# A change to a kernel

A Trainium2 kernel in raw Bass. Each change is traced through the code before it is run; then its result is given, and at the end why.

## The inputs

From the reference program:

~~~python
kernel_name = 'mk_adaln_d1_jaxref_r8_50c447'
~~~

The reference program's inputs, by name, type and shape:

~~~text
L0_attn_x: float32 [8, 256, 128]
L0_attn_W_dq: float32 [32, 128]
L0_attn_W_uq: float32 [128, 32]
L0_attn_W_dkv: float32 [32, 128]
L0_attn_W_uk: float32 [128, 32]
L0_attn_W_uv: float32 [128, 32]
L0_attn_W_o: float32 [128, 128]
L0_ffn_router_w: float32 [128, 8]
L0_ffn_expert_bias: float32 [8]
L0_ffn_w1: float32 [8, 128, 128]
L0_ffn_w2: float32 [8, 128, 128]
L0_ffn_w3: float32 [8, 128, 128]
L0_ffn_sw1: float32 [128, 128]
L0_ffn_sw2: float32 [128, 128]
L0_ffn_sw3: float32 [128, 128]
L0_c: float32 [8, 128]
L0_wmod: float32 [128, 768]
~~~

## The kernel

This version passes the check below. Parts that the changes do not touch are left out, as marked.

~~~python
import concourse.bass as bass
import concourse.mybir as mybir
from contextlib import ExitStack
F32 = mybir.dt.float32
BF16 = mybir.dt.bfloat16
ALU = mybir.AluOpType
ACT = mybir.ActivationFunctionType
AX = mybir.AxisListType
B, T, C = 8, 256, 128
NH, HS = 16, 8
E, X = 8, 9
TI = T // 128
PARTS = 3
ROWS = PARTS * PARTS * HS
MROWS = ROWS + PARTS
SPAN = NH * T
RING = 4
UNITS = 12
GROUPS = NH // 4
# ... lines 20 to 31 stand in the diff
def wait(eng, sem, value):
    if not (isinstance(value, int) and value <= 0):
        eng.wait_ge(sem, value)
def alone(eng):
    eng.nop(nofuse=True)
def cols(b, width, start=0, n=None):
    return bass.ds(b * width + start, width if n is None else n)
# ... lines 39 to 52 stand in the diff
    with ctx:
        def sb(name, shape, dt=F32):
            return ctx.enter_context(nc.sbuf_tensor(name, shape, dt))
        def sem(name):
            return ctx.enter_context(nc.semaphore(name))
        qk_dram = nc.dram_tensor("qk_parts", (B, 2, PARTS, HS * NH, T), BF16, kind="Internal").ap()
        ident = sb("ident", [128, 128])
# ... lines 60 to 71 left out
        wm = sb("wm", [C, 6 * C])
        mod = sb("mod", [C, 4, B])
        gate_att = sb("gate_att", [128, B * C])
        gate_ffn = sb("gate_ffn", [128, B * C])
        router = sb("router", [C, E]); bias = sb("bias", [128, E])
        w_up = sb("w_up", [C, X, 2, C]); w_down = sb("w_down", [C, X, C])
        x_sb = sb("x_sb", [128, B * TI * C]); x2_sb = sb("x2_sb", [128, B * TI * C])
        v_sb = sb("v_sb", [128, B * TI * C])
# ... lines 80 to 85 left out
        xn = [sb(f"xn{n}", [128, TI, C]) for n in (1, 2)]
# ... lines 87 to 93 left out
        probs = sb("probs", [128, 6, 512])
        v_ones = sb("v_ones", [128, TI, NH, 32])
        yT = sb("yT", [128, 2, T])
        y_rec = sb("y_rec", [128, TI, 4]); y = sb("y", [128, TI, NH, HS])
        y_gated = sb("y_gated", [128, TI, C])
        r_max = sb("r_max", [128, TI]); r_in = sb("r_in", [128, TI, E]); r_exp = sb("r_exp", [128, TI, E])
        r_sum = sb("r_sum", [128, TI]); r_rec = sb("r_rec", [128, TI]); score = sb("score", [128, TI, E])
        biased = sb("biased", [128, TI, E]); above = sb("above", [128, TI, E, E])
        ahead = sb("ahead", [128, TI, E, E])
# ... lines 103 to 109 stand in the diff
        names = """ld_small ld_c ld_x ld_up ld_down ld_ones k_ident k_mask k_rest k_fill
            t_setup e_setup t_gate e_gate m_tanh m_sig m_silu m_wide gs_step ga_done
            ln1_stats ln1_mv ln1_ve ln1_rstd ln1_norm xT_ready hT_ready qk_ready part1 rest1 part2 part3
            v_ready v_saved qk_stored stacked s1_ready s1_max m_part1 m_rest1 m_part2 m_rest2 m_part3
            mT_ready mT_saved m_stacked
# ... lines 115 to 121 stand in the diff
        @block.sync
        def _(sp):
            for dst, src in ((wuq, W_uq), (wo, W_o), (wdq, W_dq), (wuk, W_uk), (wuv, W_uv), (wdkv, W_dkv)):
                sp.dma_start(dst[:], src).then_inc(S["ld_small"], DMA)
            sp.dma_start(w_up[:, 0:E, 0, :], w1.rearrange("e d h -> d e h")).then_inc(S["ld_up"], DMA)
            sp.dma_start(w_up[:, 0:E, 1, :], w3.rearrange("e d h -> d e h")).then_inc(S["ld_up"], DMA)
            sp.dma_start(w_up[:, E, 0, :], sw1).then_inc(S["ld_up"], DMA)
            sp.dma_start(w_up[:, E, 1, :], sw3).then_inc(S["ld_up"], DMA)
            sp.dma_start(w_down[:, 0:E, :], w2.rearrange("e h d -> h e d")).then_inc(S["ld_down"], DMA)
            sp.dma_start(w_down[:, E, :], sw2).then_inc(S["ld_down"], DMA)
# ... lines 132 to 140 stand in the diff
                    sp.wait_ge(S["qk_stored"], b * DMA + DMA)
                    wait(sp, S["s2_ready"], (b - RING + 1) * UNITS)
                    for i in range(PARTS):
                        src = qk_dram[bass.ds(b, 1), 0, i].rearrange("b (d h) t -> (b d) (h t)", d=HS)
                        sp.dma_start(q_stack[24 * i:24 * i + 24, ring(b)],
                                     src.unsqueeze(0).to_broadcast([PARTS, HS, SPAN])).then_inc(S["stacked"], DMA)
# ... lines 147 to 154 stand in the diff
            over_slots(sp, slot)
            sp.wait_ge(S["stored"], B * DMA)
        @block.gpsimd
        def _(pool):
            g = nc.gpsimd
            g.memset(ident[:], 0.0).then_inc(S["k_ident"], 1)
# ... lines 161 to 178 left out
            def inv_std(n, b):
                pool.wait_ge(S[f"ln{n}_mv"], at(b, 1))
                alone(pool)
                g.tensor_scalar(var_eps[n - 1][:], mean_var[n - 1][:, :, 1], EPS, None, ALU.add)\
                 .then_inc(S[f"ln{n}_ve"], 1)
                pool.wait_ge(S[f"ln{n}_ve"], at(b, 1))
                wait(pool, S[f"ln{n}_norm"], b)
                g.tensor_tensor(rstd[n - 1][:], var_eps[n - 1][:], neg_half[:], ALU.pow)\
                 .then_inc(S[f"ln{n}_rstd"], 1)
            def mask(b, u):
                pool.wait_ge(S["s2_exp"], at(b, UNITS, u))
                alone(pool)
                buf = probs[:, u % 6, :]
                v = buf.rearrange("k (h q) -> k h q", h=4) if u % 3 == 2 else \
                    buf.rearrange("k (h q) -> k h q", h=2)[:, :, 0:128]
# ... lines 194 to 227 stand in the diff
                        alone(pool)
                        g.tensor_scalar(mx_parts[:, 0], m, -1.0, None, ALU.mult).then_inc(S["m_part1"], 1)
# ... lines 230 to 237 left out
                         .then_inc(S["m_rest2"], 1)
                        pool.wait_ge(S["m_rest2"], at(b, 1))
# ... lines 240 to 247 stand in the diff
        def _(act):
            a = nc.scalar
            act.dma_start(c_sb[:], c).then_inc(S["ld_c"], DMA)
            act.dma_start(wm[:], wmod).then_inc(S["ld_c"], DMA)
            for n in range(4):
                k = B * TI // 4
                act.dma_start(x_sb[:, n * k * C:(n + 1) * k * C].rearrange("p (i c) -> p i c", c=C),
                              x.rearrange("b (i p) c -> p (b i) c", p=128)[:, n * k:(n + 1) * k, :])\
                   .then_inc(S["ld_x"], DMA)
            act.dma_start(router[:], router_w).then_inc(S["ld_c"], DMA)
            act.dma_start(bias[:], expert_bias.unsqueeze(0).to_broadcast([128, E])).then_inc(S["ld_c"], DMA)
            act.wait_ge(S["e_setup"], 1)
# ... lines 260 to 320 stand in the diff
                         .then_inc(S["mT_saved"], 1)
                        act.wait_ge(S["mT_saved"], at(b, 1))
                        act.dma_start(q_stack[ROWS:MROWS, ring(b)], mx_rows[:, :]).then_inc(S["m_stacked"], DMA)
# ... lines 324 to 326 left out
        def _(dve):
# ... lines 328 to 340 left out
            v.tensor_scalar(c_sig[:], c_tanh[:], 1.0, 0.5, ALU.add, ALU.mult).then_inc(S["m_sig"], 1)
            dve.wait_ge(S["m_sig"], 1)
            v.tensor_tensor(c_silu[:], c_sig[:], cT[:], ALU.mult).then_inc(S["m_silu"], 1)
# ... lines 344 to 346 left out
            v.tensor_copy(w_vT[:], bank[3][:, 128:256]).then_inc(S["e_setup"], 1)
            dve.wait_ge(S["m_silu"], 1)
            v.tensor_copy(c_wide[:], c_silu[:].unsqueeze(2).to_broadcast([C, B, C])).then_inc(S["m_wide"], 1)
            dve.wait_ge(S["t_setup"], 5)
# ... lines 351 to 358 stand in the diff
                    dve.wait_ge(S["t_gate"], n + 1)
                    wait(dve, S["ga_done"], n)
                    v.tensor_scalar(g_sign, bank[(3, 4, 5, 7)[n]][:], 0.0, 2.0 * f, ALU.is_ge, ALU.mult)
                    v.tensor_scalar(g_neg, bank[(3, 4, 5, 7)[n]][:], -1.0, None, ALU.mult)\
                     .then_inc(S["gs_step"], 1)
                    dve.wait_ge(S["gs_step"], 2 * n + 1)
                    v.scalar_tensor_tensor(g_abs, g_neg, 0.25, bank[(3, 4, 5, 7)[n]][:], ALU.max, ALU.max)\
                     .then_inc(S["gs_step"], 1)
                    dve.wait_ge(S["gs_step"], 2 * n + 2)
                    v.scalar_tensor_tensor(dst, g_sign, -f, g_abs, ALU.add, ALU.mult)\
                     .then_inc(S["ga_done"], 1)
            def ln_stats(n, b, src):
                wait(dve, S[f"ln{n}_norm"], b)
                alone(dve)
                for i in range(TI):
                    last = v.bn_stats(stats[n - 1][:, i], src[:, cols(b, TI * C, i * C, C)])
                last.then_inc(S[f"ln{n}_stats"], 1)
                dve.wait_ge(S[f"ln{n}_stats"], at(b, 1))
                alone(dve)
                for i in range(TI):
                    last = v.bn_aggr(mean_var[n - 1][:, i], stats[n - 1][:, i])
                last.then_inc(S[f"ln{n}_mv"], 1)
            def ln_norm(n, b, src, used):
                dve.wait_ge(S[f"ln{n}_rstd"], at(b, 1))
                wait(dve, S[used], b)
                for i in range(TI):
                    last = v.tensor_scalar(xn[n - 1][:, i], src[:, cols(b, TI * C, i * C, C)],
                                           mean_var[n - 1][:, i, 0:1], rstd[n - 1][:, i:i + 1],
                                           ALU.subtract, ALU.mult)
                last.then_inc(S[f"ln{n}_norm"], 1)
            def row_max(b, u):
                dve.wait_ge(S["s1_ready"], at(b, UNITS, u))
                if u == 0:
                    wait(dve, S["m_part3"], b)
                if u < 4:
                    dst, n = mx[:, 4 * u:4 * u + 4, 0], 4
                else:
                    dst, n = mx[:, 2 * (u - 4):2 * (u - 4) + 2, 1], 2
# ... lines 397 to 418 stand in the diff
                step("r_scored", b, v.tensor_tensor(score[:], r_exp[:],
                                                    r_rec[:].unsqueeze(2).to_broadcast([128, TI, E]), ALU.mult))
                step("r_biased", b, v.tensor_tensor(biased[:], score[:],
# ... lines 422 to 426 left out
                step("r_tied", b, v.tensor_tensor(equal[:], equal[:],
                                                  earlier[:].unsqueeze(1).to_broadcast([128, TI, E, E]), ALU.mult))
                step("r_counted", b, v.tensor_tensor(above[:], above[:], equal[:], ALU.add))
                step("r_ranked", b, v.tensor_reduce(rank[:], above[:], AX.X, ALU.add))
# ... lines 431 to 497 stand in the diff
                                        gate_ffn[:, cols(b, C)].unsqueeze(1).to_broadcast([128, TI, C]),
                                        ALU.mult).then_inc(S["f_gated"], 1)
                        dve.wait_ge(S["f_gated"], at(b, 1))
# ... lines 501 to 508 stand in the diff
            mm, tr = nc.tensor.matmul, nc.tensor.transpose
            pe.wait_ge(S["k_ident"], 4)
            pe.wait_ge(S["ld_small"], 6 * DMA)
            pe.wait_ge(S["ld_c"], 4 * DMA)
            tr(bank[0][:, 0:B], c_sb[:], ident[0:B, 0:B])
            tr(bank[0][0:32, 128:256], wuq[:], ident[:])
            tr(bank[0][:, 256:384], wo[:], ident[:]).then_inc(S["t_setup"], 1)
# ... lines 516 to 518 left out
            mm(bank[1][0:32, 256:384], wuv[:], woT[:], start=True, stop=True).then_inc(S["t_setup"], 1)
            pe.wait_ge(S["e_setup"], 2)
            mm(bank[2][0:32, 0:128], wuk[:], w_q[:], start=True, stop=True).then_inc(S["t_setup"], 1)
            pe.wait_ge(S["e_setup"], 3)
            mm(bank[3][:, 0:128], wdkv[:], k_effT[:], start=True, stop=True)
            mm(bank[3][:, 128:256], wdkv[:], v_eff[:], start=True, stop=True).then_inc(S["t_setup"], 1)
            pe.wait_ge(S["m_silu"], 1)
            for n, s in enumerate((0, 1, 3, 4)):
# ... lines 527 to 540 stand in the diff
                    pe.wait_ge(S["stacked"], b * 4 * DMA + 4 * DMA)
                if u < 4:
                    mm(P_MAX[:], ident_bf[:], causal[:].rearrange("p h k -> p (h k)"), start=True, stop=False,
                       skip_group_check=True)
                    for j in range(4):
                        h = 4 * u + j
                        last = mm(P_MAX[:, j * 128:j * 128 + 128], q_stack[0:ROWS, ring(b, h * T, 128)],
                                  k_stack[0:ROWS, ring(b, h * T, 128)], start=False, stop=(j == 3),
                                  skip_group_check=True)
                else:
                    mm(P_MAX[:].rearrange("p (h k) -> p h k", h=2)[:, :, 128:256], ident_bf[:], causal[:, 0:2, :],
                       start=True, stop=False, skip_group_check=True)
                    for j in range(2):
                        h = 2 * (u - 4) + j
                        last = mm(P_MAX[:, j * T:j * T + T], q_stack[0:ROWS, ring(b, h * T + 128, 128)],
                                  k_stack[0:ROWS, ring(b, h * T, T)], start=False, stop=(j == 1),
                                  skip_group_check=True)
                last.then_inc(S["s1_ready"], 1)
            def exp_unit(b, u):
# ... lines 560 to 565 stand in the diff
                        h = 4 * g + 2 * r + j
                        last = mm(P_EXP[u % 2][:, j * T:j * T + T], k_stack[:, ring(b, h * T, 128)],
                                  q_stack[:, ring(b, h * T, T)], start=True, stop=True)
                else:
                    for j in range(4):
                        h = 4 * g + j
                        last = mm(P_EXP[u % 2][:, j * 128:j * 128 + 128],
                                  k_stack[:, ring(b, h * T + 128, 128)],
                                  q_stack[:, ring(b, h * T + 128, 128)], start=True, stop=True)
                last.then_inc(S["s2_ready"], 1)
            def probs_v(b, g):
# ... lines 577 to 587 stand in the diff
                       unit[:, j * 128:j * 128 + 128], start=True, stop=False, skip_group_check=True)
                for j in range(4):
                    unit = probs[:, (3 * g + j // 2) % 6, :]
                    last = mm(P_BACK[32 * j:32 * j + 32, 0:T], v_ones[:, 0, 4 * g + j, :],
                              unit[:, (j % 2) * T:(j % 2) * T + T], start=False, stop=True,
# ... lines 593 to 702 stand in the diff
        'L0_ffn_router_w', 'L0_ffn_expert_bias', 'L0_ffn_w1', 'L0_ffn_w2', 'L0_ffn_w3', 'L0_ffn_sw1', 'L0_ffn_sw2',
        'L0_ffn_sw3', 'L0_c', 'L0_wmod']
def kernel(**inputs):
# ... lines 706 to 710 left out
    for name in _INS:
        a = np.ascontiguousarray(inputs[name])
        arrays[f"in_{name}"] = a
        args.append(nc.dram_tensor(f"in_{name}", a.shape, mybir.dt.from_np(a.dtype), kind="ExternalInput").ap())
# ... lines 715 to 717 left out
~~~

## The check

Each version is built for the chip and then run in the instruction-level simulator with its race detector on. The run must end, and the outputs must be finite and agree with the reference within bounds. A version can fail by a data race, a semaphore race, a deadlock, NaN or inf, wrong values, a read of memory that it has not written, or a refusal by the build. The simulator fills memory that was never written with NaN and refuses most reads of bytes that still belong to an earlier tile. The race detector takes semaphore waits and drains, with what follows from them, as order. Queue order serves between TensorE's matmuls and transposes, except in the row-tile case below; on another engine it does not order a compute instruction's write after an earlier compute instruction's read, whatever the distance. It also counts as data races, when nothing orders them, two engines on one PSUM bank and 32-partition quadrant, reads included; two matmuls from different row tiles of one tiling mode into one bank and quadrant; and two Pool instructions in which different Q7 cores both read or both write the same 16 partitions, the cores being counted from each operand's start partition. A wait on an engine's compute instruction covers its earlier compute instructions. Most reads of SBUF or PSUM bytes last written under another tensor's name are refused, padding included.

## Change 1, to the kernel above

~~~diff
--- before.py
+++ after.py
@@ -20,12 +20,20 @@
 SCALE = float(HS) ** -0.5
 EPS = 1e-5
 MASKED = -1.0e38
-STEPS = 15
-HEADS_IN = (2, 3, 5, 6)
-HEADS_OUT = (3, 4, 6, 7)
-UP = 3
-FIRST, LAST = -3, B
-STEADY = range(2, B - 3)
+STEPS = 12
+LN1, X_T, QK, V = 0, 2, 3, 4
+MAX = 8
+M_SPLIT, M_T = 20, 22
+EXP = 24
+PV, Y_T = EXP + 4, EXP + 5
+RES = Y_T + 10
+LN2, H_T, ROUTE = RES + 1, RES + 2, RES + 3
+GW = ROUTE + 2
+UP = GW + 1
+HID, DOWN = UP + 1, UP + 2
+OUT = DOWN + X
+SLOTS = B + OUT // STEPS
+STEADY = range(OUT // STEPS + 1, B)
 DMA = 16
 def at(b, per, k=0):
     return b * per + k + 1
@@ -39,14 +47,33 @@
 def ring(b, start=0, n=SPAN):
     return bass.ds((b % RING) * SPAN + start, n)
 def over_slots(eng, slot):
-    def stages(t):
-        return [0 <= t + d < B for d in (3, 2, 1, 0, -1)]
-    for t in range(FIRST, STEADY.start):
-        slot(t, *stages(t))
+    for t in range(0, STEADY.start):
+        slot(t)
     with eng.Fori(STEADY.start, STEADY.stop) as t:
-        slot(t, True, True, True, True, True)
-    for t in range(STEADY.stop, LAST + 1):
-        slot(t, *stages(t))
+        slot(t)
+    for t in range(STEADY.stop, SLOTS):
+        slot(t)
+def due(t, s, first, count=1, every=1):
+    for k in range(count):
+        slots, step = divmod(first + k * every, STEPS)
+        b = t - slots
+        if step == s and (not isinstance(b, int) or 0 <= b < B):
+            yield b, k
+def wait_turn(pe, turns, me, b):
+    order = list(turns)
+    step = turns[me][0]
+    found = []
+    for name, (at_step, sem, per, k) in turns.items():
+        before = step - at_step - (order.index(name) >= order.index(me))
+        back = before // STEPS
+        if isinstance(b, int):
+            back = min(back, B - 1 - b)
+            if b + back < 0:
+                continue
+        found.append((back * STEPS + at_step, order.index(name), back, sem, per, k))
+    if found:
+        _, _, back, sem, per, k = max(found)
+        pe.wait_ge(sem, at(b + back, per, k))
 def build(nc, x, W_dq, W_uq, W_dkv, W_uk, W_uv, W_o, router_w, expert_bias,
           w1, w2, w3, sw1, sw2, sw3, c, wmod, out):
     ctx = ExitStack()
@@ -103,7 +130,7 @@
         equal = sb("equal", [128, TI, E, E]); rank = sb("rank", [128, TI, E]); gates = sb("gates", [128, TI, E])
         gates_wide = sb("gates_wide", [128, E, T])
         g_sign, g_neg, g_abs = probs[:, 0, :], probs[:, 1, :], probs[:, 2, :]
-        g_tanh = sb("g_tanh", [128, 2, T]); act_g = sb("act_g", [128, 2, T]); hidden = sb("hidden", [128, 2, T])
+        g_tanh = sb("g_tanh", [128, 2, T]); h_gated = sb("h_gated", [C, 2, T]); act_g = sb("act_g", [128, 2, T]); hidden = sb("hidden", [128, 2, T])
         f_out = sb("f_out", [128, TI, C]); o_sb = sb("o_sb", [128, TI, C])
         bank = [ctx.enter_context(nc.psum_tensor(f"bank{i}", [128, 512], F32)) for i in range(8)]
         P_MAX, P_EXP, P_UP, P_ACC, P_FRONT, P_BACK = bank[0], bank[1:3], bank[3:5], bank[5], bank[6], bank[7]
@@ -115,7 +142,7 @@
             v_placed s2_ready s2_exp s2_masked pv_ready yT_saved ytr_ready y_recip y_norm y_gate x2_ready
             ln2_stats ln2_mv ln2_ve ln2_rstd ln2_norm h2x_ready h2T_ready r_ready r_maxed r_shifted r_exped
             r_summed r_inv r_score r_biased r_ahead r_above r_equal r_tied r_counted r_ranked r_scored gates_ready
-            gw_ready gw_saved up_ready tanhed silued gated hid_ready down_ready f_gated o_ready stored"""
+            gw_ready gw_saved up_ready tanhed silued hg_ready hid_ready down_ready f_gated o_ready stored"""
         S = {n: sem(n) for n in names.split()}
         block = ctx.enter_context(nc.Block())
         N_SETUP = 4
@@ -132,9 +159,8 @@
             sp.wait_ge(S["k_fill"], 1)
             for b in range(RING):
                 sp.dma_start(k_stack[ROWS:MROWS, b * SPAN:(b + 1) * SPAN], ones_rows[:, :]).then_inc(S["ld_ones"], DMA)
-            def slot(t, LN, A, Bs, Cs, D):
-                if A:
-                    b = t + 2
+            def slot(t):
+                for b, _ in due(t, V, V):
                     sp.wait_ge(S["part3"], at(b, 1))
                     sp.dma_start(qk_dram[bass.ds(b, 1)].rearrange("b s i r t -> r (b s i) t"),
                                  qk_parts[:].rearrange("r s i t -> r (s i) t")).then_inc(S["qk_stored"], DMA)
@@ -147,8 +173,7 @@
                     src = qk_dram[bass.ds(b, 1), 1].rearrange("b i (d h) t -> (b i d) (h t)", d=HS)
                     sp.dma_start(k_stack[0:ROWS, ring(b)],
                                  src.unsqueeze(0).to_broadcast([PARTS, PARTS * HS, SPAN])).then_inc(S["stacked"], DMA)
-                if D:
-                    b = t - 1
+                for b, _ in due(t, OUT % STEPS, OUT):
                     sp.wait_ge(S["o_ready"], at(b, 1))
                     sp.dma_start(out[bass.ds(b, 1)].rearrange("b (i p) c -> p (b i) c", p=128), o_sb[:, :, :])\
                       .then_inc(S["stored"], DMA)
@@ -194,34 +219,29 @@
                 g.affine_select(out=v, in_=v, compare_op=ALU.is_ge, fill=0.0, base=0,
                                 pattern=[[0, 4 if u % 3 == 2 else 2], [1, 128]], channel_multiplier=-1)\
                  .then_inc(S["s2_masked"], 1)
-            def slot(t, LN, A, Bs, Cs, D):
-                if Cs:
-                    pool.wait_ge(S["v_saved"], at(t, 1))
-                    wait(pool, S["pv_ready"], t * GROUPS)
-                    alone(pool)
-                    g.tensor_copy(v_ones[:, :, :, 0:HS],
-                                  v_sb[:, cols(t, TI * C)].rearrange("p (i h d) -> p i h d", i=TI, h=NH))\
-                     .then_inc(S["v_placed"], 1)
+            def slot(t):
                 for s in range(STEPS):
-                    if Cs and s < 6:
-                        mask(t, 2 * s)
-                    if D and 1 <= s - UP < X:
-                        b, n = t - 1, s - UP
-                        pool.wait_ge(S["silued"], at(b, X, n))
-                        pool.wait_ge(S["gw_saved"], at(b, 4, (n - 1) // 2))
-                        g.tensor_tensor(act_g[:, n % 2, :], act_g[:, n % 2, :], gates_wide[:, n - 1, :], ALU.mult)\
-                         .then_inc(S["gated"], 1)
-                    if Cs and s < 6:
-                        mask(t, 2 * s + 1)
-                    if LN and s == 10:
-                        inv_std(1, t + 3)
-                    if A and s == 3:
-                        b = t + 2
+                    for b, _ in due(t, s, PV - 2):
+                        pool.wait_ge(S["v_saved"], at(b, 1))
+                        wait(pool, S["pv_ready"], b * GROUPS)
+                        alone(pool)
+                        g.tensor_copy(v_ones[:, :, :, 0:HS],
+                                      v_sb[:, cols(b, TI * C)].rearrange("p (i h d) -> p i h d", i=TI, h=NH))\
+                         .then_inc(S["v_placed"], 1)
+                    for b, u in due(t, s, EXP, UNITS):
+                        mask(b, u)
+                    for b, k in due(t, s, UP, E):
+                        pool.wait_ge(S["gw_saved"], at(b, 4, k // 2))
+                        wait(pool, S["up_ready"], at(b, X, k - 1))
+                        g.tensor_tensor(h_gated[:, k % 2, :], h2T[:], gates_wide[:, k, :], ALU.mult)\
+                         .then_inc(S["hg_ready"], 1)
+                    for b, _ in due(t, s, LN1):
+                        inv_std(1, b)
+                    for b, _ in due(t, s, V):
                         pool.wait_ge(S["part2"], at(b, 1))
                         g.tensor_tensor(qk_parts[:, :, 2, :], qk_rest[:], qk_parts[:, :, 1, :], ALU.subtract)\
                          .then_inc(S["part3"], 1)
-                    if Bs and s == 7:
-                        b = t + 1
+                    for b, _ in due(t, s, M_SPLIT):
                         m = mx[:].rearrange("p h i -> p (h i)")
                         pool.wait_ge(S["s1_max"], at(b, UNITS, UNITS - 1))
                         wait(pool, S["mT_ready"], b)
@@ -240,8 +260,8 @@
                         alone(pool)
                         g.tensor_scalar(mx_parts[:, 2], mx_rest[:, 1], -1.0, None, ALU.mult)\
                          .then_inc(S["m_part3"], 1)
-                    if Cs and s == 8:
-                        inv_std(2, t)
+                    for b, _ in due(t, s, RES):
+                        inv_std(2, b)
             pool.wait_ge(S["ld_c"], 4 * DMA)
             over_slots(pool, slot)
         @block.scalar
@@ -260,61 +280,53 @@
             a.activation(c_tanh[:], cT[:], ACT.Tanh, scale=0.5).then_inc(S["m_tanh"], 1)
             def exps(b, u):
                 act.wait_ge(S["s2_ready"], at(b, UNITS, u))
+                if isinstance(b, int) and b == 0 and u == 0:
+                    act.wait_ge(S["ga_done"], 4)
                 wait(act, S["pv_ready"], at(b, GROUPS, (u - 6) // 3))
                 a.activation(probs[:, u % 6, :], P_EXP[u % 2][:], ACT.Exp, scale=SCALE).then_inc(S["s2_exp"], 1)
-            def slot(t, LN, A, Bs, Cs, D):
+            def slot(t):
                 for s in range(STEPS):
-                    if Cs and s < 6:
-                        exps(t, 2 * s)
-                    if D and s == 0:
-                        b = t - 1
-                        act.wait_ge(S["h2x_ready"], at(b, 1))
-                        wait(act, S["up_ready"], b * X)
-                        a.activation(h2T[:], P_BACK[:, 0:T], ACT.Identity, bias=mod[:, 2, bass.ds(b, 1)],
-                                     scale=mod[:, 3, bass.ds(b, 1)]).then_inc(S["h2T_ready"], 1)
-                    if D and s == 1:
-                        b = t - 1
-                        act.wait_ge(S["r_shifted"], at(b, 1))
-                        wait(act, S["r_scored"], b)
-                        a.activation(r_exp[:], r_in[:], ACT.Exp).then_inc(S["r_exped"], 1)
-                    if D and 0 <= s - UP < X:
-                        b, n = t - 1, s - UP
+                    for b, u in due(t, s, EXP, UNITS):
+                        exps(b, u)
+                    for b, n in due(t, s, UP, X):
                         act.wait_ge(S["up_ready"], at(b, X, n))
                         wait(act, S["silued"], at(b, X, n - 2))
                         a.activation(g_tanh[:, n % 2, :], P_UP[n % 2][:, 0:T], ACT.Tanh, scale=0.5)\
                          .then_inc(S["tanhed"], 1)
-                    if D and 4 <= s < 8:
-                        b, p = t - 1, s - 4
+                    for b, _ in due(t, s, H_T):
+                        act.wait_ge(S["h2x_ready"], at(b, 1))
+                        wait(act, S["up_ready"], b * X)
+                        wait(act, S["hg_ready"], b * E)
+                        a.activation(h2T[:], P_BACK[:, 0:T], ACT.Identity, bias=mod[:, 2, bass.ds(b, 1)],
+                                     scale=mod[:, 3, bass.ds(b, 1)]).then_inc(S["h2T_ready"], 1)
+                    for b, _ in due(t, s, ROUTE):
+                        act.wait_ge(S["r_shifted"], at(b, 1))
+                        wait(act, S["r_scored"], b)
+                        a.activation(r_exp[:], r_in[:], ACT.Exp).then_inc(S["r_exped"], 1)
+                    for b, p in due(t, s, GW, 4, 2):
                         act.wait_ge(S["gw_ready"], at(b, 4, p))
-                        wait(act, S["gated"], b * E)
+                        wait(act, S["hg_ready"], b * E)
                         a.activation(gates_wide[:, 2 * p:2 * p + 2, :],
                                      P_FRONT[:].rearrange("p (e t) -> p e t", e=2), ACT.Copy)\
                          .then_inc(S["gw_saved"], 1)
-                    if Cs and s < 6:
-                        exps(t, 2 * s + 1)
-                    if Cs and s in HEADS_IN:
-                        g = HEADS_IN.index(s)
-                        act.wait_ge(S["pv_ready"], at(t, GROUPS, g))
-                        wait(act, S["ytr_ready"], at(t, GROUPS, g - 2))
+                    for b, g in due(t, s, PV, GROUPS, 3):
+                        act.wait_ge(S["pv_ready"], at(b, GROUPS, g))
+                        wait(act, S["ytr_ready"], at(b, GROUPS, g - 2))
                         a.activation(yT[:, g % 2, :], P_BACK[:, 0:T], ACT.Copy).then_inc(S["yT_saved"], 1)
-                    if A and s == 1:
-                        b = t + 2
+                    for b, _ in due(t, s, X_T):
                         act.wait_ge(S["xT_ready"], at(b, 1))
                         wait(act, S["v_ready"], b)
                         a.activation(hT[:], P_FRONT[:, 0:T], ACT.Identity, bias=mod[:, 0, bass.ds(b, 1)],
                                      scale=mod[:, 1, bass.ds(b, 1)]).then_inc(S["hT_ready"], 1)
-                    if A and s == 2:
-                        b = t + 2
+                    for b, _ in due(t, s, QK):
                         act.wait_ge(S["qk_ready"], at(b, 1))
                         wait(act, S["qk_stored"], b * DMA)
                         a.activation(qk_parts[:, :, 0, :], P_FRONT[:].rearrange("p (s t) -> p s t", s=2), ACT.Copy)\
                          .then_inc(S["part1"], 1)
-                    if A and s == 3:
-                        b = t + 2
+                    for b, _ in due(t, s, V):
                         act.wait_ge(S["rest1"], at(b, 1))
                         a.activation(qk_parts[:, :, 1, :], qk_rest[:], ACT.Copy).then_inc(S["part2"], 1)
-                    if Bs and s == 8:
-                        b = t + 1
+                    for b, _ in due(t, s, M_T):
                         act.wait_ge(S["mT_ready"], at(b, 1))
                         wait(act, S["m_stacked"], b * DMA)
                         a.activation(mx_rows[:], P_FRONT[0:96, 0:64].bitcast(BF16), ACT.Copy)\
@@ -351,8 +363,8 @@
             for n, plus in enumerate((0.0, 1.0, 0.0, 1.0)):
                 last = v.tensor_scalar(mod[:, n], bank[4][:, n * B:n * B + B], plus, None, ALU.add)
             last.then_inc(S["e_setup"], 1)
-            def gate_tables():
-                for n in range(4):
+            def gate_table(which):
+                for n in which:
                     half = n % 2
                     dst = (gate_att if n < 2 else gate_ffn)[:, half * 512:half * 512 + 512]
                     f = 1.0 if n < 2 else 0.5
@@ -397,22 +409,20 @@
                 v.tensor_reduce(dst, P_MAX[:].rearrange("p (h k) -> p h k", h=n), AX.X, ALU.max)\
                  .then_inc(S["s1_max"], 1)
             def hidden_of(b, n):
-                if n == 0:
-                    dve.wait_ge(S["silued"], at(b, X, 0))
-                else:
-                    dve.wait_ge(S["gated"], at(b, E, n - 1))
+                dve.wait_ge(S["silued"], at(b, X, n))
                 wait(dve, S["down_ready"], at(b, X, n - 2))
                 v.tensor_tensor(hidden[:, n % 2, :], P_UP[n % 2][:, T:2 * T], act_g[:, n % 2, :], ALU.mult)\
                  .then_inc(S["hid_ready"], 1)
             def step(sem_name, b, instruction):
                 instruction.then_inc(S[sem_name], 1)
                 dve.wait_ge(S[sem_name], at(b, 1))
-            def route(b):
+            def shift_logits(b):
                 src = P_BACK[:, 0:TI * E].rearrange("p (i e) -> p i e", i=TI)
                 dve.wait_ge(S["r_ready"], at(b, 1))
                 step("r_maxed", b, v.tensor_reduce(r_max[:], src, AX.X, ALU.max))
                 v.tensor_tensor(r_in[:], src, r_max[:].unsqueeze(2).to_broadcast([128, TI, E]),
                                 ALU.subtract).then_inc(S["r_shifted"], 1)
+            def choose(b):
                 dve.wait_ge(S["r_exped"], at(b, 1))
                 step("r_summed", b, v.tensor_reduce(r_sum[:], r_exp[:], AX.X, ALU.add))
                 step("r_inv", b, v.reciprocal(r_rec[:], r_sum[:]))
@@ -431,67 +441,61 @@
                 wait(dve, S["gw_ready"], b * 4)
                 v.scalar_tensor_tensor(gates[:], rank[:], 1.5, score[:], ALU.is_lt, ALU.mult)\
                  .then_inc(S["gates_ready"], 1)
-            def slot(t, LN, A, Bs, Cs, D):
+            def slot(t):
                 for s in range(STEPS):
-                    if Bs and s < 6:
-                        row_max(t + 1, 2 * s)
-                    if D and 0 <= s - UP < X:
-                        b, n = t - 1, s - UP
+                    for b, u in due(t, s, MAX, UNITS):
+                        row_max(b, u)
+                    for b, n in due(t, s, HID, X):
+                        hidden_of(b, n)
+                    for b, n in due(t, s, UP, X):
                         dve.wait_ge(S["tanhed"], at(b, X, n))
                         wait(dve, S["hid_ready"], at(b, X, n - 2))
                         v.scalar_tensor_tensor(act_g[:, n % 2, :], g_tanh[:, n % 2, :], 1.0,
                                                P_UP[n % 2][:, 0:T], ALU.add, ALU.mult)\
                          .then_inc(S["silued"], 1)
-                    if Bs and s < 6:
-                        row_max(t + 1, 2 * s + 1)
-                    if D and s == 1:
-                        route(t - 1)
-                    if D and 1 <= s - UP <= X:
-                        hidden_of(t - 1, s - UP - 1)
-                    if LN and s == 10:
-                        b = t + 3
-                        dve.wait_ge(S["ld_x"], 4 * DMA)
-                        ln_stats(1, b, x_sb)
-                    if LN and s == 11:
-                        ln_norm(1, t + 3, x_sb, "xT_ready")
-                    if Cs and s in HEADS_OUT:
-                        g = HEADS_OUT.index(s)
-                        src = P_BACK[:, 0:T].rearrange("p (i h r) -> p i h r", i=TI, h=4)
-                        dve.wait_ge(S["ytr_ready"], at(t, GROUPS, g))
-                        wait(dve, S["y_norm"], at(t, GROUPS, g - 1))
-                        v.reciprocal(y_rec[:], src[:, :, :, HS]).then_inc(S["y_recip"], 1)
-                        dve.wait_ge(S["y_recip"], at(t, GROUPS, g))
-                        if g == 0:
-                            wait(dve, S["y_gate"], t)
-                        v.tensor_tensor(y[:, :, 4 * g:4 * g + 4, :], src[:, :, :, 0:HS],
-                                        y_rec[:].unsqueeze(3).to_broadcast([128, TI, 4, HS]), ALU.mult)\
-                         .then_inc(S["y_norm"], 1)
-                    if A and s == 2:
-                        b = t + 2
+                    for b, _ in due(t, s, QK):
                         dve.wait_ge(S["part1"], at(b, 1))
                         wait(dve, S["part3"], b)
                         v.tensor_tensor(qk_rest[:], P_FRONT[:].rearrange("p (s t) -> p s t", s=2),
                                         qk_parts[:, :, 0, :], ALU.subtract).then_inc(S["rest1"], 1)
-                    if A and s == 3:
-                        b = t + 2
+                    for b, _ in due(t, s, V):
                         dve.wait_ge(S["v_ready"], at(b, 1))
                         v.tensor_copy(v_sb[:, cols(b, TI * C)], P_FRONT[:, 0:TI * C]).then_inc(S["v_saved"], 1)
-                    if Cs and s == 8:
-                        dve.wait_ge(S["y_norm"], at(t, GROUPS, GROUPS - 1))
-                        wait(dve, S["x2_ready"], t)
+                    for b, g in due(t, s, Y_T, GROUPS, 3):
+                        src = P_BACK[:, 0:T].rearrange("p (i h r) -> p i h r", i=TI, h=4)
+                        dve.wait_ge(S["ytr_ready"], at(b, GROUPS, g))
+                        wait(dve, S["y_norm"], at(b, GROUPS, g - 1))
+                        v.reciprocal(y_rec[:], src[:, :, :, HS]).then_inc(S["y_recip"], 1)
+                        dve.wait_ge(S["y_recip"], at(b, GROUPS, g))
+                        if g == 0:
+                            wait(dve, S["y_gate"], b)
+                        v.tensor_tensor(y[:, :, 4 * g:4 * g + 4, :], src[:, :, :, 0:HS],
+                                        y_rec[:].unsqueeze(3).to_broadcast([128, TI, 4, HS]), ALU.mult)\
+                         .then_inc(S["y_norm"], 1)
+                    for b, _ in due(t, s, RES):
+                        dve.wait_ge(S["y_norm"], at(b, GROUPS, GROUPS - 1))
+                        wait(dve, S["x2_ready"], b)
                         v.tensor_tensor(y_gated[:], y[:].rearrange("p i h d -> p i (h d)"),
-                                        gate_att[:, cols(t, C)].unsqueeze(1).to_broadcast([128, TI, C]),
+                                        gate_att[:, cols(b, C)].unsqueeze(1).to_broadcast([128, TI, C]),
                                         ALU.mult).then_inc(S["y_gate"], 1)
-                        dve.wait_ge(S["y_gate"], at(t, 1))
-                        v.tensor_tensor(x2_sb[:, cols(t, TI * C)], x_sb[:, cols(t, TI * C)],
+                        dve.wait_ge(S["y_gate"], at(b, 1))
+                        v.tensor_tensor(x2_sb[:, cols(b, TI * C)], x_sb[:, cols(b, TI * C)],
                                         y_gated[:].rearrange("p i c -> p (i c)"), ALU.add)\
                          .then_inc(S["x2_ready"], 1)
-                        dve.wait_ge(S["x2_ready"], at(t, 1))
-                        ln_stats(2, t, x2_sb)
-                    if Cs and s == 9:
-                        ln_norm(2, t, x2_sb, "h2x_ready")
-                    if D and s == STEPS - 1:
-                        b = t - 1
+                        dve.wait_ge(S["x2_ready"], at(b, 1))
+                        ln_stats(2, b, x2_sb)
+                    for b, _ in due(t, s, LN2):
+                        ln_norm(2, b, x2_sb, "h2x_ready")
+                    for b, _ in due(t, s, ROUTE):
+                        shift_logits(b)
+                    for b, _ in due(t, s, ROUTE + 1):
+                        choose(b)
+                    for b, _ in due(t, s, LN1):
+                        dve.wait_ge(S["ld_x"], 4 * DMA)
+                        ln_stats(1, b, x_sb)
+                    for b, _ in due(t, s, LN1 + 1):
+                        ln_norm(1, b, x_sb, "xT_ready")
+                    for b, _ in due(t, s, OUT):
                         dve.wait_ge(S["down_ready"], at(b, X, X - 1))
                         wait(dve, S["o_ready"], b)
                         v.tensor_tensor(f_out[:], P_ACC[:, 0:TI * C].rearrange("p (i c) -> p i c", i=TI),
@@ -501,8 +505,8 @@
                         wait(dve, S["stored"], b * DMA)
                         v.tensor_tensor(o_sb[:].rearrange("p i c -> p (i c)"), f_out[:].rearrange("p i c -> p (i c)"),
                                         x2_sb[:, cols(b, TI * C)], ALU.add).then_inc(S["o_ready"], 1)
-                if isinstance(t, int) and t == FIRST + 1:
-                    gate_tables()
+                    if isinstance(t, int) and t == 1 and s % 3 == 1:
+                        gate_table([s // 3])
             over_slots(dve, slot)
         @block.tensor
         def _(pe):
@@ -527,14 +531,19 @@
                 last = mm(bank[4][:, n * B:n * B + B], wm[:, s * C:(s + 1) * C], c_silu[:], start=True, stop=True)
             last.then_inc(S["t_setup"], 1)
             pe.wait_ge(S["e_setup"], N_SETUP + 1)
-            def gate_tables():
+            def gate_table(n):
                 pe.wait_ge(S["m_wide"], 1)
-                for n in range(4):
-                    s = 2 if n < 2 else 5
-                    for k in range(4):
-                        last = mm(bank[(3, 4, 5, 7)[n]][:, k * C:(k + 1) * C], c_wide[:, 4 * (n % 2) + k, :],
-                                  wm[:, s * C:(s + 1) * C], start=True, stop=True)
-                    last.then_inc(S["t_gate"], 1)
+                s = 2 if n < 2 else 5
+                for k in range(4):
+                    last = mm(bank[(3, 4, 5, 7)[n]][:, k * C:(k + 1) * C], c_wide[:, 4 * (n % 2) + k, :],
+                              wm[:, s * C:(s + 1) * C], start=True, stop=True)
+                last.then_inc(S["t_gate"], 1)
+            front = {**{f"gates{p}": (GW + 2 * p, S["gw_saved"], 4, p) for p in range(4)},
+                     "x": (X_T, S["hT_ready"], 1, 0), "qk": (QK, S["rest1"], 1, 0), "v": (V, S["v_saved"], 1, 0),
+                     "m": (M_T, S["mT_saved"], 1, 0)}
+            back = {**{f"pv{g}": (PV + 3 * g, S["yT_saved"], GROUPS, g) for g in range(GROUPS)},
+                    **{f"y{g}": (Y_T + 3 * g, S["y_norm"], GROUPS, g) for g in range(GROUPS)},
+                    "h": (H_T, S["h2T_ready"], 1, 0), "logits": (ROUTE, S["r_shifted"], 1, 0)}
             def max_unit(b, u):
                 wait(pe, S["s1_max"], b * UNITS + u)
                 if u == 0:
@@ -560,6 +569,8 @@
                 wait(pe, S["s2_exp"], b * UNITS + u - 1)
                 if u == 0:
                     pe.wait_ge(S["m_stacked"], b * DMA + DMA)
+                    if isinstance(b, int) and b == 0:
+                        pe.wait_ge(S["ld_ones"], RING * DMA)
                 g, r = divmod(u, 3)
                 if r < 2:
                     for j in range(2):
@@ -577,11 +588,9 @@
                 pe.wait_ge(S["s2_masked"], at(b, UNITS, 3 * g + 2))
                 if g == 0:
                     pe.wait_ge(S["v_placed"], at(b, 1))
-                    wait(pe, S["r_shifted"], b)
-                elif g == 2:
-                    pe.wait_ge(S["y_norm"], at(b, GROUPS, 1))
-                else:
-                    pe.wait_ge(S["yT_saved"], at(b, GROUPS, g - 1))
+                    if isinstance(b, int) and b == 0:
+                        pe.wait_ge(S["ga_done"], 4)
+                wait_turn(pe, back, f"pv{g}", b)
                 for j in range(4):
                     unit = probs[:, (3 * g + 2) % 6, :]
                     mm(P_BACK[32 * j:32 * j + 32, 128:T], v_ones[:, 1, 4 * g + j, :],
@@ -593,110 +602,87 @@
                               skip_group_check=True)
                 last.then_inc(S["pv_ready"], 1)
             def y_back(b, g):
-                pe.wait_ge(S["yT_saved"], at(b, GROUPS, g | 1))
-                if g % 2:
-                    pe.wait_ge(S["y_norm"], at(b, GROUPS, g - 1))
+                pe.wait_ge(S["yT_saved"], at(b, GROUPS, g))
+                wait_turn(pe, back, f"y{g}", b)
                 for i in range(TI):
                     last = tr(P_BACK[:, i * 128:i * 128 + 128], yT[:, g % 2, i * 128:i * 128 + 128], ident[:])
                 last.then_inc(S["ytr_ready"], 1)
-            def slot(t, LN, A, Bs, Cs, D):
+            def slot(t):
                 for s in range(STEPS):
-                    if Cs and s < 6:
-                        exp_unit(t, 2 * s)
-                    if Bs and s < 6:
-                        max_unit(t + 1, 2 * s)
-                    if D and s == 0:
-                        b = t - 1
-                        pe.wait_ge(S["ln2_norm"], at(b, 1))
-                        for i in range(TI):
-                            last = tr(P_BACK[:, i * 128:i * 128 + 128], xn[1][:, i, :], ident[:])
-                        last.then_inc(S["h2x_ready"], 1)
-                    if D and s == 1:
-                        b = t - 1
-                        pe.wait_ge(S["h2T_ready"], at(b, 1))
-                        for i in range(TI):
-                            last = mm(P_BACK[:, i * E:i * E + E], h2T[:, i * 128:i * 128 + 128], router[:],
-                                      start=True, stop=True)
-                        last.then_inc(S["r_ready"], 1)
-                    if D and 0 <= s - UP < X:
-                        b, n = t - 1, s - UP
+                    for b, u in due(t, s, EXP, UNITS):
+                        exp_unit(b, u)
+                    for b, n in due(t, s, UP, X):
                         e = (n - 1) % X
+                        if isinstance(b, int) and b == 0:
+                            pe.wait_ge(S["ld_up"], 4 * DMA)
                         wait(pe, S["hid_ready"], at(b, X, n - 2))
-                        for k in range(2):
-                            last = mm(P_UP[n % 2][:, k * T:k * T + T], w_up[:, e, k, :], h2T[:],
-                                      start=True, stop=True)
-                        last.then_inc(S["up_ready"], 1)
-                    if Cs and s < 6:
-                        exp_unit(t, 2 * s + 1)
-                    if Bs and s < 6:
-                        max_unit(t + 1, 2 * s + 1)
-                    if D and 4 <= s < 8:
-                        b, p = t - 1, s - 4
-                        if p == 0:
-                            pe.wait_ge(S["gates_ready"], at(b, 1))
-                            if A:
-                                pe.wait_ge(S["v_saved"], at(t + 2, 1))
-                            else:
-                                pe.wait_ge(S["mT_saved"], min(t + 1, B))
-                        wait(pe, S["gw_saved"], at(b, 4, p - 1))
+                        mm(P_UP[n % 2][:, 0:T], w_up[:, e, 0, :], h2T[:], start=True, stop=True)
+                        if n:
+                            pe.wait_ge(S["hg_ready"], at(b, E, n - 1))
+                        mm(P_UP[n % 2][:, T:2 * T], w_up[:, e, 1, :], h_gated[:, (n - 1) % 2, :] if n else h2T[:],
+                           start=True, stop=True).then_inc(S["up_ready"], 1)
+                    for b, u in due(t, s, MAX, UNITS):
+                        max_unit(b, u)
+                    for b, p in due(t, s, GW, 4, 2):
+                        pe.wait_ge(S["gates_ready"], at(b, 1))
+                        wait_turn(pe, front, f"gates{p}", b)
                         for k in range(2):
                             for i in range(TI):
                                 last = tr(P_FRONT[:, k * T + i * 128:k * T + i * 128 + 128],
                                           gates[:, i, 2 * p + k:2 * p + k + 1].to_broadcast([128, 128]),
                                           ident[:])
                         last.then_inc(S["gw_ready"], 1)
-                    if A and s == 1:
-                        b = t + 2
+                    for b, _ in due(t, s, X_T):
                         pe.wait_ge(S["ln1_norm"], at(b, 1))
-                        wait(pe, S["v_saved"], b)
-                        wait(pe, S["mT_saved"], b - 1)
+                        wait_turn(pe, front, "x", b)
                         for i in range(TI):
                             last = tr(P_FRONT[:, i * 128:i * 128 + 128], xn[0][:, i, :], ident[:])
                         last.then_inc(S["xT_ready"], 1)
-                    if A and s == 2:
-                        b = t + 2
+                    for b, _ in due(t, s, QK):
                         pe.wait_ge(S["hT_ready"], at(b, 1))
                         mm(P_FRONT[:, 0:T], w_qT[:], hT[:], start=True, stop=True)
                         mm(P_FRONT[:, T:2 * T], w_kT[:], hT[:], start=True, stop=True).then_inc(S["qk_ready"], 1)
-                    if A and s == 3:
-                        b = t + 2
-                        pe.wait_ge(S["rest1"], at(b, 1))
+                    for b, _ in due(t, s, V):
+                        wait_turn(pe, front, "v", b)
                         for i in range(TI):
                             last = mm(P_FRONT[:, i * C:i * C + C], hT[:, i * 128:i * 128 + 128], w_vT[:],
                                       start=True, stop=True)
                         last.then_inc(S["v_ready"], 1)
-                    if D and 0 <= s - UP - 2 < X:
-                        b, n = t - 1, s - UP - 2
+                    for b, n in due(t, s, DOWN, X):
                         e = (n - 1) % X
                         pe.wait_ge(S["hid_ready"], at(b, X, n))
                         if n == 0:
                             wait(pe, S["f_gated"], b)
+                            if isinstance(b, int) and b == 0:
+                                pe.wait_ge(S["ld_down"], 2 * DMA)
                         for i in range(TI):
                             last = mm(P_ACC[:, i * C:i * C + C], hidden[:, n % 2, i * 128:i * 128 + 128],
                                       w_down[:, e, :], start=(n == 0 and i == 0), stop=(n == X - 1),
                                       skip_group_check=True)
                         last.then_inc(S["down_ready"], 1)
-                    if Cs and s in HEADS_IN:
-                        probs_v(t, HEADS_IN.index(s))
-                    if Cs and s in HEADS_OUT:
-                        y_back(t, HEADS_OUT.index(s))
-                    if Bs and s == 8:
-                        b = t + 1
+                    for b, g in due(t, s, PV, GROUPS, 3):
+                        probs_v(b, g)
+                    for b, g in due(t, s, Y_T, GROUPS, 3):
+                        y_back(b, g)
+                    for b, _ in due(t, s, H_T):
+                        pe.wait_ge(S["ln2_norm"], at(b, 1))
+                        wait_turn(pe, back, "h", b)
+                        for i in range(TI):
+                            last = tr(P_BACK[:, i * 128:i * 128 + 128], xn[1][:, i, :], ident[:])
+                        last.then_inc(S["h2x_ready"], 1)
+                    for b, _ in due(t, s, ROUTE):
+                        pe.wait_ge(S["h2T_ready"], at(b, 1))
+                        for i in range(TI):
+                            last = mm(P_BACK[:, i * E:i * E + E], h2T[:, i * 128:i * 128 + 128], router[:],
+                                      start=True, stop=True)
+                        last.then_inc(S["r_ready"], 1)
+                    for b, _ in due(t, s, M_T):
                         pe.wait_ge(S["m_part3"], at(b, 1))
-                        if A:
-                            pe.wait_ge(S["v_saved"], at(b + 1, 1))
-                        if D:
-                            pe.wait_ge(S["gw_saved"], at(t - 1, 4, 3))
+                        wait_turn(pe, front, "m", b)
                         tr(P_FRONT[0:96, 0:64].bitcast(BF16), mx_parts[:].rearrange("p i m -> p (i m)"),
                            ident_bf[:]).then_inc(S["mT_ready"], 1)
-                if isinstance(t, int) and t == FIRST + 1:
-                    gate_tables()
-                if isinstance(t, int) and t == FIRST + 2:
-                    pe.wait_ge(S["ga_done"], 4)
-                    pe.wait_ge(S["k_mask"], 2)
-                    pe.wait_ge(S["ld_ones"], RING * DMA)
-                    pe.wait_ge(S["ld_up"], 4 * DMA)
-                    pe.wait_ge(S["ld_down"], 2 * DMA)
+                    if isinstance(t, int) and t == 1 and s % 3 == 1:
+                        gate_table(s // 3)
             pe.wait_ge(S["k_mask"], 2)
             over_slots(pe, slot)
 _INS = ['L0_attn_x', 'L0_attn_W_dq', 'L0_attn_W_uq', 'L0_attn_W_dkv', 'L0_attn_W_uk', 'L0_attn_W_uv', 'L0_attn_W_o',
~~~

### Trace

1. The hunks, in order.
 - Constants: LN1=0, X_T=2, QK=3, V=4, MAX=8, M_SPLIT=20, M_T=22, EXP=24, PV=28, Y_T=29, RES=39, LN2=40, H_T=41, ROUTE=42, GW=44, UP=45, HID=46, DOWN=47, OUT=56; SLOTS=12, STEADY=5..7.
 - New `due` and `wait_turn`; `over_slots` drops its flags.
 - `h_gated` (2 KiB per partition); semaphore `gated` becomes `hg_ready`.
 - SP, Pool, ACT, DVE and PE slots are rescheduled; the gate multiplies h2T before w3 instead of act_g.
 - Gate tables are spread over slot 1; load waits move to b=0; P_FRONT (bank 6) and P_BACK (bank 7) take `wait_turn`.

2. Does the loop index stay legal? In `Fori`, b = t − slots with slots 0..4, so b runs from 1 to 7. `due` skips its bound check there, and none is needed. Unrolled t=0..4 and 8..11 are bounded by `0 <= b < B`. OUT for b=7 falls at t=11, the last slot. All `b == 0` branches occur at t<=4, where b is a Python int.

3. Does the arithmetic survive the move? Expert n=0 is e=8, ungated, and uses h2T. For n>=1, e=n-1 and `h_gated[(n-1)%2]` holds k=n-1, built with `gates_wide[:, k, :]`. The w3 product is linear in its input, so scaling tokens before it equals scaling act_g after. The 0.5 in gate_ffn stays.

4. `h_gated` reuse. Pool writes k after `up_ready >= 9b+k`, so up 0..k-1 are done; the slot's former reader is up n=k-1, reading k-2. For k=0 the wait 9b covers the whole preceding batch. PE reads only after `hg_ready >= 8b+n`. h2T is ready for Pool through gw_saved, gates_ready, r_exped, r_shifted, r_ready and h2T_ready.

5. h2T rewrite: ACT waits `up_ready` 9b and `hg_ready` 8b, covering PE and Pool readers; the router matmul precedes those ups on PE. UP n=8 of b-1 falls on residue 5, the same as H_T of b, but PE, ACT and DVE all place UP first. gates_wide is rewritten only after all 8b hg products.

6. P_UP: PE's n waits hid n-2; hid n-2 follows silued, which follows tanhed, so both halves have been read. ACT tanh and DVE silu on one bank are chained by tanhed. `hidden_of` now waits `silued` n, hence up_ready. act_g waits hid n-2, and hidden waits down n-2. No remaining line uses `gated`.

7. Does `wait_turn` select the true predecessor on P_FRONT? Residues: gates2 0, gates3 then x 2, qk 3, v 4, gates0 8, gates1 then m 10. PE's code order at 2 and 10 is GW before X_T and before M_T, which agrees with the dictionary. For x at b, gates3 gives (2-50)//12 = -4, batch b-4, in the same step, so `gw_saved` is waited. For m at b=0, v gives 18//12 = 1, v of batch 1, time 16; that is the last real user when gates do not yet exist. QK makes no call, but `hT_ready` is x's consumer. rest1 follows part1, so both qk readers are covered.

8. Tail: at t=9, gates of b=6 gives x back=3, capped to 1, time 14; a later real user wins the max. The order index is unique, so semaphores are never compared.

9. P_BACK: residues pv 4,7,10,1; y 5,8,11,2; h 5 after y0; logits 6. PE places PV, Y_T, H_T, ROUTE in that order. pv1 waits r_shifted of b-1; h waits y_norm of y0; y waits its own yT_saved. Logits wait h2T_ready, h's consumer. No two users overlap.

10. Could h at residue 5 deadlock? It needs DVE's y_norm in step 5, behind MAX, HID n=7 and UP n=8. Row max needs PE's earlier max; HID needs down 5 from residue 4; UP n=8 needs ACT tanh, whose up_ready PE issued already and whose hg 7 belongs to residue 4. No cycle forms.

11. Step 8: DVE `row_max(b,0)` waits m_part3 of b-1, done by Pool at the same residue. Ahead of it Pool has only mask u=8, fed by ACT and PE, neither waiting on DVE's step 8 before then. s1_max of b-1 closed at residue 7. PE's max waits `stacked`; in the slots, SP's earlier waits are part3 and qk_stored of that batch, old exps and o_ready of slot t-1.

12. Probabilities: u's slot is freed by `pv_ready` at (u-6)//3; u=6 at step 30 needs PV 0 at 28. Masks for 3g+2 are at 26+3g, before 28+3g. v_ones at 26 waits the previous batch's last PV, at relative step 25. yT waits ytr g-2.

13. Gate tables at t=1: PE fills banks 3,4,5,7 at s=1,4,7,10, and DVE uses probs 0..2 as scratch. ACT's first exp and PE's first PV wait `ga_done` 4; UP and DOWN come later on PE than that wait. DVE reads gate_att after y_norm, which follows that PE wait, so its own write is ordered. Setup uses banks 3 and 4 too; PE waits `e_setup` at N_SETUP+1 first.

14. DMAs: q_stack for b waits s2_ready 12(b-3), all exps of b-4. The Trainium skill warns that two DMA batches sharing a semaphore can satisfy a wait early. Here stacked for b+1 needs part3(b+1), which needs PE past its stacked(b) wait, so counts do not mix. `stored` likewise is waited before o_sb is rewritten. ld_ones, ld_up, ld_down and m_stacked precede their first reads.

15. Same-engine hazards on DVE: r_max is rewritten after r_exped of the former batch; rank after down_ready, which follows gates_ready; f_out after o_ready; mean_var after ln_norm. var_eps on Pool is guarded by ln_mv, which follows the previous norm. These are semaphores, not queue order.

16. Legality: the new Pool instruction is a multiply with all operands in SBUF from partition 0; the Trainium skill bars GpSimd from PSUM. PE reads h_gated as a [128,256] moving operand, with 256 fp32 columns in one bank. Growth is 2 KiB; the full total cannot be formed from the printed lines.

17. Weighing: no step leaves an unordered access or a cycle. The riskiest new access is Pool rewriting `h_gated` against PE's w3 read, closed by `wait(pool, S["up_ready"], at(b, X, k - 1))`. Next is the bank-sharing table, whose order matches PE's code. The forecast is a pass, with residual doubt over the amount rescheduled.

Verdict before the run: it passes the check (chance of passing: 82 in 100).

### Result

The version passed the check.

## Why change 1 passed

A near version failed with a data race:

~~~text
RaceCondition: Single-core race (core 0)
WRITE(probs) without proper synchronization with prior op WRITE(probs) which is DVE instruction #60, but this WRITE is only synchronized with DVE instructions through #59.
Prior Instruction I-1731 : DVE TensorScalarPtr wait:S[ga_done]>=3 out=[dt.float32@probs_set:[[3072, 128], [1, 512]]] in=[dt.float32@bank7_set:[[512, 128], [1, 512]], 0, 1] op0=AluOpType.is_ge reverse0=False op1=AluOpType.mult reverse1=False apply_transpose=False is_tensor_scalar_addr=False is_scalar_tensor_tensor=False is_tensor_tensor_scan=False negate_second_output=False 
[cut]
~~~

From that version to this one:

~~~diff
--- before.py
+++ after.py
@@ -222,5 +222,5 @@
             def slot(t):
                 for s in range(STEPS):
-                    for b, _ in due(t, s, EXP):
+                    for b, _ in due(t, s, PV - 2):
                         pool.wait_ge(S["v_saved"], at(b, 1))
                         wait(pool, S["pv_ready"], b * GROUPS)
@@ -281,4 +281,6 @@
             def exps(b, u):
                 act.wait_ge(S["s2_ready"], at(b, UNITS, u))
+                if isinstance(b, int) and b == 0 and u == 0:
+                    act.wait_ge(S["ga_done"], 4)
                 wait(act, S["pv_ready"], at(b, GROUPS, (u - 6) // 3))
                 a.activation(probs[:, u % 6, :], P_EXP[u % 2][:], ACT.Exp, scale=SCALE).then_inc(S["s2_exp"], 1)
~~~

The easiest place to break is `probs`. The setup borrows it: `g_sign, g_neg, g_abs = probs[:, 0, :], probs[:, 1, :], probs[:, 2, :]`. The change moves the last gate table to `t == 1`, `s` = 10, while the exponentials of batch 0 start at EXP = 24, which is t = 2, s = 0. PE reaches `exp_unit(0, 0)` without waiting for that table's DVE work, so `s2_ready` does not order ACT after it.

In this version ACT waits first: `act.wait_ge(S["ga_done"], 4)`. The fourth increment sits on the last `scalar_tensor_tensor`, and a wait on it covers DVE's earlier writes and reads of the three rows. Later exponentials follow on ACT's queue.

The near version lacked that wait. Its message names DVE #60, `is_ge` on bank7 with `wait:S[ga_done]>=3`, which is the fourth table's `g_sign` write. The other write was ordered only through #59. That write is cut from the message; it is likely ACT's first exponential. PE's own `ga_done` wait comes only in `probs_v` at step 28, too late for it. The rule comes from the check: only semaphore waits and drains, with what follows from them, order two engines.

On a chip. No chip run of this version is shown, and a pass in the simulator leaves that open.

The trace in hindsight. Step 13 decided it: it names the scratch rows and the ACT wait on `ga_done` 4. Step 17 ranked `h_gated` as riskiest instead.

Step 6, "PE's n waits hid n-2", used to show both halves read, is false at n = 0: the value is 9b-1, through n = 7, yet n = 8 also uses `P_UP[0]` and slot 0. PE's earlier DOWN wait for n = 8 (residue 7, value 9b) closes it before UP at residue 9.

Step 5, "PE, ACT and DVE all place UP first": DVE has no `H_T` work; PE and ACT do.

Step 4, "the slot's former reader is up n=k-1", is false at k = 1: up n = 0 reads `h2T`, and the slot's former reader is up n = 8 of the batch before, which the value 9b+1 also covers.

Step 13 relies partly on left-out setup lines. The pass settles the deadlock doubts of steps 10 and 11 in the simulator.

To carry over. When rescheduling moves setup work that borrows a buffer closer to that buffer's first real use, check that every engine that writes the buffer waits for the borrower's last instruction itself or through a chain; a later wait on another engine does not serve.
